# A change to a kernel

A Trainium2 kernel in raw Bass. Each change is traced through the code before it is run; then its result is given, and at the end why.

## The inputs

From the reference program:

~~~python
kernel_name = 'mk_conv_preact_d4_conv_nchw512_r2_dc5b54'
~~~

The reference program's inputs, by name, type and shape:

~~~text
x: float32 [32, 256, 28, 28]
L0_conv_gate_w: float32 [8, 256]
L0_conv_gate_b: float32 [8]
L0_conv_expert_w: float32 [8, 256, 256]
L1_conv_dw_w: float32 [256, 1, 3, 3]
L1_conv_dw_b: float32 [256]
L1_conv_bn1_g: float32 [256]
L1_conv_bn1_b: float32 [256]
L1_conv_bn1_m: float32 [256]
L1_conv_bn1_v: float32 [256]
L1_conv_pw_w: float32 [256, 256, 1, 1]
L1_conv_pw_b: float32 [256]
L1_conv_bn2_g: float32 [256]
L1_conv_bn2_b: float32 [256]
L1_conv_bn2_m: float32 [256]
L1_conv_bn2_v: float32 [256]
L2_conv_Wqkv: float32 [256, 768]
L2_conv_bqkv: float32 [768]
L2_conv_Wln: float32 [256, 256]
L2_conv_bln: float32 [256]
~~~

## The kernel

This version passes the check below. Parts that the changes do not touch are left out, as marked.

~~~python
from contextlib import ExitStack
import concourse.bass as bass
from concourse import mybir
ALU = mybir.AluOpType
ACT = mybir.ActivationFunctionType
F32 = mybir.dt.float32
F32R = mybir.dt.float32r
BF16 = mybir.dt.bfloat16
AX = mybir.AxisListType
P = 128
IMAGES = 32
C = 256
J = C // P
H = W = 28
HW = H * W
HALF = HW // 2
EXPERTS = 8
# ... lines 18 to 20 left out
TOK = 112
M = HW // TOK
BOX_ROWS = 3
STRIPS = 4
SUB = P // STRIPS
PACKED = EXPERTS // STRIPS
GATE_STEPS = 15
XW = HW + 2
UNROLL = 2
STAGES = 7
# ... lines 31 to 38 left out
QUARTER = HW // STRIPS
GN_SQ, GN_VAR, GN_R, GN_DONE = 1, 2, 3, 4
class Image:
# ... lines 42 to 47 left out
    def times(self, per, more=0):
        if self.pair is None:
            return per * self.offset + more
        return self.pair * (per * UNROLL) + (per * self.offset + more)
    @property
    def odd(self):
# ... lines 54 to 61 left out
    def first(self):
# ... lines 63 to 66 left out
class Count:
    def __init__(self, sem, per=1):
        self.sem, self.per = sem, per
    def at(self, image, count=None):
        return image.times(self.per, self.per if count is None else count)
class DmaCount:
    def __init__(self, sems):
        self.sems = sems
    def of(self, image):
        return self.sems[image.odd]
    def at(self, image):
        turn = 16 * (image.offset // 2 + 1)
        return turn if image.pair is None else image.pair * 16 + turn
def build(nc, x, gate_wT, gate_b, expert_rows, mix_pattern, dw_w, channel_params, pw_wT, w_qk, b_qk, w_vT, w_ln, group_mean, ident, out):
    with ExitStack() as ctx:
        def sb(name, shape, dt=F32):
            return ctx.enter_context(nc.sbuf_tensor(name, shape, dt))
        def sem(name):
            return ctx.enter_context(nc.semaphore(name))
        def sig(name, per=1):
            return Count(sem(name), per)
# ... lines 88 to 104 left out
        bn_scale = sb("bn_scale", [P, 2, J])
        bn_shift = sb("bn_shift", [P, 2, J])
        bn_tmp = sb("bn_tmp", [P, 2, J])
        qk_mean = sb("qk_mean", [P, J, 2])
        bqk_mean = sb("bqk_mean", [1, 2])
# ... lines 110 to 117 stand in the diff
        h = sb("h", [P, 2, J, HW])
        x2 = sb("x2", [P, 2, J, HW])
        xn2 = sb("xn2", [P, J, HW])
        xn2_parts = sb("xn2_parts", [P, 2, J, HW], F32R)
        q2 = sb("q2", [P, J, HW])
# ... lines 123 to 125 left out
        q4 = fourth[:, 0:J * HW].rearrange("p (j n) -> p j n", j=J)
        junk = sb("junk", [P, M * C], BF16)
# ... lines 128 to 130 left out
        hq_parts = sb("hq_parts", [P, 2, J, HW], F32R)
        h_parts, q_parts = hq_parts, hq_parts
        x3 = sb("x3", [P, J, HW])
# ... lines 134 to 137 left out
        wv_ln = x2[:, 1].rearrange("p j n -> p (j n)")[:, 0:2 * J * C].rearrange("p (w j n) -> p w j n", w=2, j=J)
# ... lines 139 to 142 left out
        gn_in = sb("gn_in", [P, 4, 4])
        gn_avg = sb("gn_avg", [P, 4, 4])
# ... lines 145 to 148 left out
        gn_r, gn_s = gn_rs[:, 0], gn_rs[:, 1]
# ... lines 150 to 153 left out
        zz = sb("zz", [P, 2, EXPERTS, EXPERTS])
        excess = sb("excess", [P, EXPERTS])
        support = sb("support", [P, 2, EXPERTS])
        tau = sb("tau", [P, 4])
# ... lines 158 to 164 stand in the diff
        ymask = sb("ymask", [P, J])
        k_sum = sb("k_sum", [TOK, M])
        k_eps = sb("k_eps", [TOK, M])
        k_rec = sb("k_rec", [TOK, M])
# ... lines 169 to 174 left out
        conv_ps = ctx.enter_context(nc.psum_tensor("conv_ps", [P, 4, 512], F32))
        tile_ps = ctx.enter_context(nc.psum_tensor("tile_ps", [P, 3, 512], F32))
        small_ps = ctx.enter_context(nc.psum_tensor("small_ps", [P, 512], F32))
        held = {name: sem(f"held_{name}") for name in ("dve", "pool", "sp")}
        def hold(eng, name):
            eng.sem_inc(held[name], 1)
# ... lines 181 to 185 left out
        setup_pe = sem("setup_pe")
        setup_pool = sem("setup_pool")
        bias_moved = sem("bias_moved")
        x_loaded = DmaCount([sem("x_loaded_even"), sem("x_loaded_odd")])
# ... lines 190 to 196 stand in the diff
        mean_column = sig("mean_column")
# ... lines 198 to 204 stand in the diff
        dw_step = [sig(f"dw_step{j}", TAPS) for j in range(J)]
        h_ready = sig("h_ready", J)
        h_over_sum = sig("h_over_sum", J)
        hmask_step = sig("hmask_step")
# ... lines 209 to 212 left out
        y_over_sum = sig("y_over_sum", J)
# ... lines 214 to 253 left out
        x_dram = x.rearrange("b (j p) h w -> b p j (h w)", p=P)
        out_dram = out.rearrange("b (j p) h w -> b p j (h w)", p=P)
        def half(j):
            return slice(j * P, (j + 1) * P)
        def split(tile):
            return tile.rearrange("p (a n) -> p a n", a=2)
# ... lines 260 to 264 left out
        def x3_of(E):
            return x1[:, E.odd] if E.pair is None and E.offset == IMAGES - 1 else x3[:]
        def image_rows(tile):
            return tile.rearrange("p (h w) -> p h w", w=W)
        def conv_banks(j):
            return conv_ps[:, 2 * j:2 * j + 2, 0:HALF]
        def run(eng, step):
            first, last = 8, IMAGES - 2
            for t in range(-1, first):
                step(Image(None, t))
            with eng.Fori(first // UNROLL, last // UNROLL) as pair:
# ... lines 276 to 282 left out
        gate_loads = [
            (gmean[:], group_mean),
            (gate_w_sb[:], gate_wT.rearrange("(j p) k -> p j k", p=P)),
            (gate_b_sb[:], gate_b[None, :].to_broadcast([P, EXPERTS])),
# ... lines 287 to 294 left out
            (dw_sb[:], dw_w.rearrange("(j p) a b c -> p j (a b c)", p=P)),
            (idn[:], ident),
            (pw_raw, pw_wT.rearrange("(j p) o -> p j o", p=P)),
        ]
# ... lines 299 to 305 stand in the diff
                sp.dma_start(dst, src).then_inc(w_loaded, 16)
            for g in range(PACKED):
                for s in range(STRIPS):
                    sp.dma_start(expert_sb[:, g, s, :], expert_rows[:, g, s, :]).then_inc(experts_loaded, 16)
            def step(t):
                Z, E, F = t + 1, t - 4, t - 5
                if Z.active and (Z.pair is not None or Z.offset > 0):
# ... lines 313 to 319 stand in the diff
                    sp.dma_start(out_dram[E.times(1)], x3[:]).then_inc(stored.of(E), 16)
                if F.in_tail:
                    for j in range(J):
                        sp.wait_ge(tail_step.sem, tail_step.at(F - (IMAGES - TAIL), 5 * (j + 1)))
                        sp.dma_start(out_dram[F.offset][:, j, :], x3_of(F)[:, j, :]).then_inc(tail_stored, 16)
            run(sp, step)
            sp.wait_ge(tail_stored, 16 * J * TAIL)
            for last in (Image(None, IMAGES - TAIL - 2), Image(None, IMAGES - TAIL - 1)):
                sp.wait_ge(stored.of(last), stored.at(last))
                for rows in rows_added:
                    sp.wait_ge(rows.of(last), rows.at(last))
        @block.tensor
        def _(pe):
            def setup():
                pe.wait_ge(w_loaded, LOADED)
                for i in range(J):
                    for d in range(J):
                        mm = nc.tensor.matmul(tile_ps[:, 0, i * C:(i + 1) * C], wvT_sb[:, d, half(i)],
                                              wln_sb[:, d, :], start=(d == 0), stop=(d == J - 1))
                mm.then_inc(setup_pe, 1)
                for o in range(J):
                    for d in range(J):
                        mm = nc.tensor.matmul(tile_ps[:, 1, o:o + 1], wln_sb[:, d, half(o)], bv_col[:, d:d + 1],
# ... lines 343 to 346 left out
                for d in range(J):
                    mm = nc.tensor.matmul(tile_ps[:, 2, 0:C], bv_col[:, d:d + 1].to_broadcast([P, P]), wln_sb[:, d, :],
                                          start=(d == 0), stop=(d == J - 1))
                mm.then_inc(setup_pe, 1)
# ... lines 351 to 360 left out
            def group_means(Z, A, C_, E):
                if A.active:
                    pe.wait_ge(gate_step.sem, gate_step.at(A, 4))
                elif A.started:
# ... lines 365 to 370 stand in the diff
                        pe.wait_ge(gn_sums[layer].sem, gn_sums[layer].at(img))
                nc.tensor.matmul(small_ps[:, 0:16], gmean[:], gn_in[:].rearrange("p l n -> p (l n)"), start=True,
                                 stop=True).then_inc(gn_mm.sem, 1)
            def gate_logits(A):
                pe.wait_ge(gn_read.sem, gn_read.at(A))
                pe.wait_ge(gate_step.sem, gate_step.at(A, 3))
                for j in range(J):
                    mm = nc.tensor.matmul(small_ps[:, 0:EXPERTS], ones[:], gate_in[:, j, :], start=(j == 0),
                                          stop=(j == J - 1))
                mm.then_inc(gate_mm.sem, 1)
            def conv_tile(j, parts, first=True, last=True):
                for i, (wt, act) in enumerate(parts):
                    for a in range(2):
                        mm = nc.tensor.matmul(conv_ps[:, 2 * j + a, 0:HALF], wt[:, half(j)],
                                              act[:, a * HALF:(a + 1) * HALF],
                                              start=(first and i == 0), stop=(last and i == len(parts) - 1),
                                              skip_group_check=True)
                return mm
            def by_parts(wt, act):
                return [(wt[:, u, i, :], act[:, v, i, :]) for i in range(J) for u, v in ((0, 0), (0, 1), (1, 0))]
            def to_tokens(b, bank, source):
                for s, m in enumerate(PAIRS[b]):
                    for i in range(J):
                        mm = nc.tensor.transpose(tile_ps[0:TOK, bank, s * C + i * P:s * C + (i + 1) * P],
                                                 source[:, i, m * TOK:(m + 1) * TOK], idn[:])
                return mm
            def key_sums(D):
# ... lines 398 to 401 left out
                for n in range(2 * M):
                    m, strip = n % M, n % STRIPS
                    weight, keys, cols = (k_rec[:, m:m + 1], k2, slice(0, C)) if n < M else (k_rec2[:, m:m + 1], k4, slice(C, 2 * C))
                    mm = nc.tensor.matmul(tile_ps[strip * SUB:(strip + 1) * SUB, KSUM_BANK, cols],
                                          weight.to_broadcast([TOK, SUB]), keys[:, m, :], start=(m < STRIPS),
                                          stop=(m + STRIPS >= M), skip_group_check=True)
                mm.then_inc(ksum_mm.sem, 1)
            def key_norms(E):
                pe.wait_ge(ksum_read.sem, ksum_read.at(E))
                for c in range(J):
                    mm = nc.tensor.matmul(tile_ps[:, KSUM_BANK, c:c + 1], k_rows[:, 1, half(c)], ones[:, 0:1], start=True,
                                          stop=True, skip_group_check=True)
                mm.then_inc(knorm_mm.sem, 1)
            def attention_weights(E):
                pe.wait_ge(kx_lo.sem, kx_lo.at(E))
                pe.wait_ge(ksum_read.sem, ksum_read.at(E))
                for c in range(J):
                    dst = tile_ps[:, ATTN_BANK, c * C:(c + 1) * C]
                    nc.tensor.matmul(dst, k_rows[:, 0, half(c)], bv_ln[:], start=True, stop=False)
                    for i in range(J):
                        for u, v in ((0, 0), (0, 1), (1, 0)):
                            mm = nc.tensor.matmul(dst, kx_parts[:, u, i, half(c)], w_out[:, v, i, :], start=False,
                                                  stop=(i == J - 1 and u == 1))
                mm.then_inc(attn_w_mm.sem, 1)
            def value_out(B, D, E, F, j):
                wait_free((B, x1_ready, j + 1), (D, y_ready, j + 1), (E, q2_ready, j + 1))
                conv_tile(j, by_parts(w_out, xn2_parts), last=False).then_inc(value_mm.sem, 1)
            def attention_out(E, j):
                pe.wait_ge(attn_lo.sem, attn_lo.at(E))
                pe.wait_ge(q_lo.sem, q_lo.at(E))
                conv_tile(j, by_parts(attn_parts, q_parts), first=False).then_inc(attn_mm.sem, 1)
# ... lines 433 to 437 left out
            def keys(D):
                pe.wait_ge(xn2_lo.sem, xn2_lo.at(D))
                before = [[(D - 1, attn_lo, J)], [(D - 1, kx_lo, 1)], [(D - 1, knorm_read, 1)], [(D, k2_ready, 2)]]
                for b in range(4):
                    wait_free(*before[b])
                    for s, m in enumerate(PAIRS[b]):
                        dst = tile_ps[0:TOK, K_BANK[b], s * C:(s + 1) * C]
                        nc.tensor.matmul(dst, ones16[:], bqk16[:, C:2 * C], start=True, stop=False)
                        for i in range(J):
                            for u, v in ((0, 0), (0, 1), (1, 0)):
                                mm = nc.tensor.matmul(dst, xn2_parts[:, u, i, m * TOK:(m + 1) * TOK],
                                                      wqk[:, v, i, C:2 * C], start=False, stop=(i == J - 1 and u == 1))
                    mm.then_inc(k_mm.sem, 1)
# ... lines 451 to 454 left out
            def query_sums(D):
                pe.wait_ge(q4_ready.sem, q4_ready.at(D))
                pe.wait_ge(xT_ready.sem, xT_ready.at(D, 4))
                for j in range(J):
                    for s in range(STRIPS):
                        mm = nc.tensor.matmul(tile_ps[s * SUB:(s + 1) * SUB, Q4_BANK, 0:QUARTER], ones[:, 0:SUB],
                                              q4[:, j, s * QUARTER:(s + 1) * QUARTER], start=(j == 0), stop=(j == J - 1),
                                              skip_group_check=True)
                mm.then_inc(q4_sum.sem, 1)
            def query_scales(D):
                pe.wait_ge(alpha_step.sem, alpha_step.at(D))
                pe.wait_ge(xT_ready.sem, xT_ready.at(D, 6))
                for a in range(2):
                    for s in range(2):
                        row = (2 * a + s) * SUB
                        mm = nc.tensor.matmul(tile_ps[:, ALPHA_BANK[a], s * QUARTER:(s + 1) * QUARTER],
                                              idn[:, row:row + 1].to_broadcast([P, P]), q_alpha[:, 1, :], start=True,
                                              stop=True)
                    mm.then_inc(alpha_mm.sem, 1)
# ... lines 474 to 479 left out
            def mix_experts(A):
                pe.wait_ge(experts_loaded, EXPERTS_LOADED)
                pe.wait_ge(gate_step.sem, gate_step.at(A))
                for g in range(PACKED):
                    for s in range(STRIPS):
                        mm = nc.tensor.matmul(small_ps[s * SUB:(s + 1) * SUB, :], mix_w[:, g, :], expert_sb[:, g, s, :],
# ... lines 486 to 502 stand in the diff
                pe.wait_ge(xT_ready.sem, xT_ready.at(D))
                for i in range(J):
                    for m in range(M):
                        mm = nc.tensor.matmul(tile_ps[:, KX_BANK, i * C:(i + 1) * C], xT[:, m, half(i)], k2[:, m, :],
                                              start=(m == 0), stop=(m == M - 1))
                mm.then_inc(kx_mm.sem, 1)
            def step(t):
                Z, A, B, C_, D, E, F = (t + 1 - n for n in range(STAGES))
                if E.active:
                    value_out(B, D, E, F, 0)
                    key_norms(E)
                    attention_weights(E)
                    value_out(B, D, E, F, 1)
                if A.active:
                    gate_logits(A)
                if t.first:
# ... lines 519 to 535 left out
                if t.first:
# ... lines 537 to 541 left out
                if t.pair is not None or t.offset < IMAGES + STAGES - 3:
                    group_means(Z, A, C_, E)
            run(pe, step)
        @block.vector
        def _(dve):
# ... lines 547 to 551 left out
            def parts_of(dst, source):
                did(nc.vector.tensor_copy(dst[:, 0], source))
                did(nc.vector.tensor_tensor(dst[:, 1], source, dst[:, 0].bitcast(F32), ALU.subtract))
            dve.wait_ge(gate_loaded, GATE_LOADED)
            def setup_weights():
                dve.wait_ge(w_loaded, LOADED)
                for j in range(J):
                    for s in range(2):
                        cols = slice(s * C, (s + 1) * C)
                        did(nc.vector.tensor_reduce(qk_mean[:, j, s:s + 1], wqk_raw[:, j, cols], AX.X, ALU.add))
                        did(nc.vector.tensor_scalar(qk_mean[:, j, s:s + 1], qk_mean[:, j, s:s + 1], 1.0 / C, None, ALU.mult))
                        did(nc.vector.tensor_scalar(wqk_raw[:, j, cols], wqk_raw[:, j, cols], qk_mean[:, j, s:s + 1], None,
                                                    ALU.subtract))
                for s in range(2):
                    cols = slice(s * C, (s + 1) * C)
                    did(nc.vector.tensor_reduce(bqk_mean[:, s:s + 1], bqk_row[:, cols], AX.X, ALU.add))
                    did(nc.vector.tensor_scalar(bqk_mean[:, s:s + 1], bqk_mean[:, s:s + 1], 1.0 / C, None, ALU.mult))
                    did(nc.vector.tensor_scalar(bqk_row[:, cols], bqk_row[:, cols], bqk_mean[:, s:s + 1], None,
                                                ALU.subtract))
                did(nc.vector.tensor_copy(bqk_parts[:, 0, :], bqk_row))
                did(nc.vector.tensor_tensor(bqk_rest[:, 0, :], bqk_row, bqk_parts[:, 0, :], ALU.subtract))
# ... lines 573 to 592 left out
            def variances(A):
# ... lines 594 to 598 left out
                nc.vector.tensor_tensor(gn_sq[:], mean, mean, ALU.mult).then_inc(gn.sem, 1)
                dve.wait_ge(gn.sem, gn.at(A, GN_SQ))
                nc.vector.scalar_tensor_tensor(gn_var[:], mean_sq, GN_EPS, gn_sq[:], ALU.add,
                                               ALU.subtract).then_inc(gn.sem, 1)
            def scales_shifts(A):
                dve.wait_ge(gn_sqrt.sem, gn_sqrt.at(A))
                nc.vector.reciprocal(gn_r, gn_sd[:]).then_inc(gn.sem, 1)
                dve.wait_ge(gn.sem, gn.at(A, GN_R))
                nc.vector.scalar_tensor_tensor(gn_s, gn_avg[:, :, 0:2], -1.0, gn_r, ALU.mult,
                                               ALU.mult).then_inc(gn.sem, 1)
            def box_scale(A, F):
# ... lines 610 to 612 left out
                nc.vector.tensor_scalar(box_rs[:], gn_rs[:, :, 3, :], 1.0 / TAPS, None, ALU.mult).then_inc(box_scaled.sem, 1)
            def gate_logits(A):
                s = gate_step
                dve.wait_ge(gn.sem, gn.at(A))
                nc.vector.scalar_tensor_tensor(pooled[:, 0, :], gn_in[:, 0, 0:2], 1.0 / HW, gn_r[:, 0, :], ALU.mult,
                                               ALU.mult).then_inc(s.sem, 1)
                dve.wait_ge(s.sem, s.at(A, 1))
                nc.vector.tensor_tensor(pooled[:, 1, :], pooled[:, 0, :], gn_s[:, 0, :], ALU.add).then_inc(s.sem, 1)
                dve.wait_ge(s.sem, s.at(A, 2))
                nc.vector.tensor_tensor(gate_in[:], gate_w_sb[:],
                                        pooled[:, 1, :].unsqueeze(2).to_broadcast([P, J, EXPERTS]),
                                        ALU.mult).then_inc(s.sem, 1)
            def sparsemax(A):
                s = gate_step
                dve.wait_ge(gate_mm.sem, gate_mm.at(A))
                nc.vector.tensor_tensor(z[:], small_ps[:, 0:EXPERTS], gate_b_sb[:], ALU.add).then_inc(s.sem, 1)
                dve.wait_ge(s.sem, s.at(A, 4))
                nc.vector.tensor_tensor(zz[:, 0], z[:].unsqueeze(1).to_broadcast([P, EXPERTS, EXPERTS]),
                                        z[:].unsqueeze(2).to_broadcast([P, EXPERTS, EXPERTS]),
                                        ALU.subtract).then_inc(s.sem, 1)
# ... lines 633 to 635 left out
                nc.vector.tensor_reduce(excess[:], zz[:, 1], AX.X, ALU.add).then_inc(s.sem, 1)
                dve.wait_ge(s.sem, s.at(A, 7))
                nc.vector.tensor_scalar(support[:, 0, :], excess[:], 1.0, None, ALU.is_lt).then_inc(s.sem, 1)
                nc.vector.scalar_tensor_tensor(support[:, 1, :], excess[:], 1.0, z[:], ALU.is_lt,
                                               ALU.mult).then_inc(s.sem, 1)
                dve.wait_ge(s.sem, s.at(A, 9))
                nc.vector.tensor_reduce(tau[:, 0:2], support[:], AX.X, ALU.add).then_inc(s.sem, 1)
# ... lines 643 to 645 left out
                nc.vector.scalar_tensor_tensor(tau[:, 3:4], tau[:, 1:2], 1.0, tau[:, 2:3], ALU.subtract,
                                               ALU.mult).then_inc(s.sem, 1)
                dve.wait_ge(s.sem, s.at(A, 12))
                nc.vector.scalar_tensor_tensor(gate[:], z[:], tau[:, 3:4], mix_const[:, 0:EXPERTS], ALU.subtract,
                                               ALU.mult).then_inc(s.sem, 1)
                dve.wait_ge(s.sem, s.at(A, 13))
                nc.vector.tensor_reduce(gate_own[:], gate[:].rearrange("p (g k) -> p g k", g=PACKED), AX.X,
                                        ALU.add).then_inc(s.sem, 1)
# ... lines 654 to 657 left out
                nc.vector.scalar_tensor_tensor(mix_w[:], gate_own[:].unsqueeze(2).to_broadcast([P, PACKED, SUB]), zeros[:],
                                               mix_const[:, EXPERTS:].unsqueeze(1).to_broadcast([P, PACKED, SUB]),
                                               ALU.max, ALU.mult).then_inc(s.sem, 1)
            def depthwise(B, turns):
                for j, tap in TAP_TURNS[turns]:
                    if tap == 0:
                        dve.wait_ge(xpad_ready.sem, xpad_ready.at(B, j + 1))
                        if (B - 2).active:
                            dve.wait_ge(h_lo.sem, h_lo.at(B - 2))
                    acc = h[:, B.odd, j, :].rearrange("p (h w) -> p h w", w=W)
                    view = xpad[:, j, tap // 3:tap // 3 + H, tap % 3:tap % 3 + W]
                    scalar = dw_sb[:, j, tap:tap + 1]
                    if tap == 0:
                        dve.wait_ge(w_loaded, LOADED)
                        ins = nc.vector.tensor_scalar(acc, view, scalar, None, ALU.mult)
                    else:
                        dve.wait_ge(dw_step[j].sem, dw_step[j].at(B, tap))
                        ins = nc.vector.scalar_tensor_tensor(acc, view, scalar, acc, ALU.mult, ALU.add)
                    ins.then_inc(dw_step[j].sem, 1)
            def h_mask(C_):
                dve.wait_ge(h_over_sum.sem, h_over_sum.at(C_))
# ... lines 679 to 681 left out
            def h_low(C_):
                for j in range(J):
                    dve.wait_ge(h_hi.sem, h_hi.at(C_, j + 1))
                    nc.vector.scalar_tensor_tensor(h_parts[:, 1, j, :], h[:, C_.odd, j, :], hmask[:, j:j + 1],
                                                   h_parts[:, 0, j, :].bitcast(F32), ALU.mult,
                                                   ALU.subtract).then_inc(h_lo.sem, 1)
            def make_x2(C_):
                dve.wait_ge(y_ready.sem, y_ready.at(C_))
                dve.wait_ge(y_over_sum.sem, y_over_sum.at(C_))
                nc.vector.tensor_scalar(ymask[:], y_over[:], 0.0, None, ALU.is_gt).then_inc(ymask_step.sem, 1)
                dve.wait_ge(ymask_step.sem, ymask_step.at(C_))
                for j in range(J):
# ... lines 694 to 699 stand in the diff
                for j in range(J):
# ... lines 701 to 707 stand in the diff
                    dve.wait_ge(stored.of(E - 1), stored.at(E - 1))
                for j in range(J):
                    if (E - 1).active:
                        dve.wait_ge(x3pad_ready.sem, x3pad_ready.at(E - 1, j + 1))
                    dve.wait_ge(attn_mm.sem, attn_mm.at(E, j + 1))
                    nc.vector.scalar_tensor_tensor(split(x3_of(E)[:, j, :]), conv_banks(j), b_out[:, j:j + 1],
                                                   split(x2[:, E.odd, j, :]), ALU.add, ALU.add,
                                                   accum_out=gn_in[:, 3, j:j + 1]).then_inc(x3_ready.sem, 1)
            def box_in_tail(F):
                s, turn = tail_step, F - (IMAGES - TAIL)
                for rows in rows_added:
                    last = Image(None, IMAGES - TAIL - 1)
                    dve.wait_ge(rows.of(last), rows.at(last))
                for j in range(J):
# ... lines 722 to 724 left out
                    nc.vector.tensor_tensor(rows[:, 1:1 + H, :], pad[:, 1:1 + H, 0:W], inner, ALU.add).then_inc(s.sem, 1)
                    dve.wait_ge(s.sem, s.at(turn, done + 1))
                    nc.vector.tensor_tensor(rows[:, 1:1 + H, :], rows[:, 1:1 + H, :], pad[:, 1:1 + H, 2:2 + W],
                                            ALU.add).then_inc(s.sem, 1)
                    dve.wait_ge(s.sem, s.at(turn, done + 2))
                    nc.vector.tensor_tensor(inner, rows[:, 0:H, :], rows[:, 1:1 + H, :], ALU.add).then_inc(s.sem, 1)
                    dve.wait_ge(s.sem, s.at(turn, done + 3))
                    nc.vector.tensor_tensor(inner, inner, rows[:, 2:2 + H, :], ALU.add).then_inc(s.sem, 1)
                    dve.wait_ge(s.sem, s.at(turn, done + 4))
                    nc.vector.tensor_tensor(image_rows(out), image_rows(out), inner, ALU.add).then_inc(s.sem, 1)
            def box_row_sums(F):
                dve.wait_ge(x3pad_ready.sem, x3pad_ready.at(F))
                dve.wait_ge(setup_pool, SETUP_POOL)
                if (F - 1).active:
                    for rows in rows_added:
                        dve.wait_ge(rows.of(F - 1), rows.at(F - 1))
                nc.vector.tensor_tensor(*row_operands(0), ALU.add).then_inc(row_step.sem, 1)
                dve.wait_ge(row_step.sem, row_step.at(F, 1))
                nc.vector.tensor_tensor(*row_operands(1), ALU.add).then_inc(row_step.sem, 1)
            def q_low(E):
                for j in range(J):
                    dve.wait_ge(q_hi.sem, q_hi.at(E, j + 1))
                    nc.vector.tensor_tensor(q_parts[:, 1, j, :], q2[:, j, :], q_parts[:, 0, j, :].bitcast(F32),
                                            ALU.subtract).then_inc(q_lo.sem, 1)
# ... lines 749 to 753 left out
            def attention_weights_low(E):
                dve.wait_ge(attn_hi.sem, attn_hi.at(E))
                for c in range(J):
                    nc.vector.scalar_tensor_tensor(attn_parts[:, 1, c, :], tile_ps[:, ATTN_BANK, c * C:(c + 1) * C],
                                                   k_inv[:, 1, c:c + 1], attn_parts[:, 0, c, :].bitcast(F32),
                                                   ALU.mult, ALU.subtract).then_inc(attn_lo.sem, 1)
            def x2_low(D):
                for j in range(J):
                    dve.wait_ge(xn2_hi.sem, xn2_hi.at(D, j + 1))
                    nc.vector.tensor_tensor(xn2_parts[:, 1, j, :], xn2[:, j, :], xn2_parts[:, 0, j, :].bitcast(F32),
                                            ALU.subtract).then_inc(xn2_lo.sem, 1)
            def reciprocal_sums(D):
                dve.wait_ge(k2_ready.sem, k2_ready.at(D))
                nc.vector.tensor_scalar(k_eps[:], k_sum[:], DIV_EPS, None, ALU.add).then_inc(rec_step.sem, 1)
# ... lines 768 to 772 left out
                nc.vector.tensor_tensor(k_rec2[:], k_rec[:], k_rec[:], ALU.mult).then_inc(rec_step.sem, 1)
            def q_scales(D):
                dve.wait_ge(q_root.sem, q_root.at(D))
                nc.vector.tensor_scalar(q_alpha[:, 0, :], q_norm[:], NORM_EPS * DIV_EPS, float(HW) ** 0.5, ALU.max,
                                        ALU.mult).then_inc(alpha_step.sem, 1)
# ... lines 778 to 781 left out
            def scale_q(D):
                for a in range(2):
                    dve.wait_ge(alpha_mm.sem, alpha_mm.at(D, a + 1))
                    tokens = q2[:, :, a * HALF:(a + 1) * HALF]
                    nc.vector.tensor_tensor(tokens, tokens, tile_ps[:, ALPHA_BANK[a], 0:HALF].unsqueeze(1).to_broadcast([P, J, HALF]),
                                            ALU.mult).then_inc(qa_ready.sem, 1)
            def kx_low(E):
                dve.wait_ge(kx_hi.sem, kx_hi.at(E))
                nc.vector.tensor_tensor(kx_parts[:, 1], tile_ps[:, KX_BANK, :].rearrange("p (i c) -> p i c", i=J),
                                        kx_parts[:, 0].bitcast(F32), ALU.subtract).then_inc(kx_lo.sem, 1)
            def step(t):
                Z, A, B, C_, D, E, F = (t + 1 - n for n in range(STAGES))
# ... lines 794 to 802 left out
                    q_low(E)
                if B.active:
                    depthwise(B, slice(0, 1))
                if E.active:
# ... lines 807 to 812 stand in the diff
                    x2_low(D)
                if E.active:
                    make_x3(E)
                if B.active:
                    depthwise(B, slice(1, 3))
                if C_.active:
                    h_mask(C_)
                if F.in_tail:
                    box_in_tail(F)
                elif F.active:
# ... lines 823 to 828 stand in the diff
                    depthwise(B, slice(3, 12))
                if D.active:
                    q_scales(D)
                if C_.active:
                    make_x2(C_)
                if B.active and not D.active:
                    depthwise(B, slice(12, None))
# ... lines 836 to 839 left out
                if B.active and D.active:
                    depthwise(B, slice(12, None))
# ... lines 842 to 845 left out
        def _(act):
# ... lines 847 to 860 left out
            def sum_squares(layer, img, source, ready):
                for j in range(J):
                    act.wait_ge(ready.sem, ready.at(img, j + 1))
                    nc.scalar.activation(junk[:, j * HW:(j + 1) * HW], source[:, j, :], ACT.Square,
                                         accum_out=gn_in[:, layer, 2 + j:3 + j]).then_inc(gn_sums[layer].sem, 1)
            def normalise(A, layer, outs, source, signal):
                act.wait_ge(gn.sem, gn.at(A))
                for j in range(J):
                    nc.scalar.activation(outs[j], source[j], ACT.Identity, bias=gn_s[:, layer, j:j + 1],
                                         scale=gn_r[:, layer, j:j + 1]).then_inc(signal.sem, 1)
            def normalise_x2(A, D):
# ... lines 872 to 874 left out
                normalise(A, 2, [xn2[:, j, :] for j in range(J)], [x2[:, D.odd, j, :] for j in range(J)], xn2_ready)
            def normalise_x3(F):
# ... lines 877 to 880 left out
                act.wait_ge(box_scaled.sem, box_scaled.at(F))
                for j in range(J):
                    nc.scalar.activation(x3pad[:, j, 1:1 + H, 1:1 + W], image_rows(x3_of(F)[:, j, :]),
                                         ACT.Identity, bias=box_rs[:, 1, j:j + 1],
# ... lines 885 to 910 stand in the diff
                elif (D - 1).active:
                    act.wait_ge(attn_mm.sem, attn_mm.at(D - 1))
                act.wait_ge(qa_ready.sem, qa_ready.at(D))
                for j in range(J):
                    nc.scalar.copy(q_parts[:, 0, j, :], q2[:, j, :]).then_inc(q_hi.sem, 1)
            def copy_tokens(D, tiles):
# ... lines 917 to 919 left out
                for m in tiles:
                    act.wait_ge(xT_mm.sem, xT_mm.at(D, m // 2 + 1))
                    nc.scalar.activation(xT[:, m, :], tile_ps[0:TOK, XT_BANK[m // 2], m % 2 * C:(m % 2 + 1) * C],
                                         ACT.Identity, scale=k_rec[:, m:m + 1]).then_inc(xT_ready.sem, 1)
            def key_rows(E):
# ... lines 925 to 927 left out
                nc.scalar.copy(k_rows[:], tile_ps[:, KSUM_BANK, :].rearrange("p (a c) -> p a c", a=2)).then_inc(ksum_read.sem, 1)
            def key_norms(E):
                act.wait_ge(knorm_mm.sem, knorm_mm.at(E))
                nc.scalar.activation(k_norm[:], tile_ps[:, KSUM_BANK, 0:J], ACT.Sqrt, scale=1.0 / SUB).then_inc(knorm_read.sem, 1)
            def fourth_powers(D):
                act.wait_ge(k2_ready.sem, k2_ready.at(D))
                act.wait_ge(q4_sum.sem, q4_sum.at(D))
                nc.scalar.activation(k4[:], k2[:], ACT.Square).then_inc(k4_ready.sem, 1)
            def attention_weights_high(E):
                act.wait_ge(attn_w_mm.sem, attn_w_mm.at(E))
                act.wait_ge(kinv_step.sem, kinv_step.at(E))
                for c in range(J):
                    nc.scalar.activation(attn_parts[:, 0, c, :], tile_ps[:, ATTN_BANK, c * C:(c + 1) * C],
                                         ACT.Identity, scale=k_inv[:, 1, c:c + 1]).then_inc(attn_hi.sem, 1)
            def x2_high(D):
# ... lines 943 to 945 left out
                for j in range(J):
                    nc.scalar.copy(xn2_parts[:, 0, j, :], xn2[:, j, :]).then_inc(xn2_hi.sem, 1)
            def relu_h(B, j):
                act.wait_ge(dw_step[j].sem, dw_step[j].at(B))
                nc.scalar.activation(h[:, B.odd, j, :], h[:, B.odd, j, :], ACT.Relu, bias=bn_shift[:, 0, j:j + 1],
                                     scale=bn_scale[:, 0, j:j + 1]).then_inc(h_ready.sem, 1)
# ... lines 952 to 960 stand in the diff
                if (C_ - 2).active:
                    act.wait_ge(attn_mm.sem, attn_mm.at(C_ - 2))
                for j in range(J):
                    nc.scalar.activation(h_parts[:, 0, j, :], h[:, C_.odd, j, :], ACT.Identity,
                                         scale=hmask[:, j:j + 1]).then_inc(h_hi.sem, 1)
# ... lines 966 to 974 stand in the diff
                    act.wait_ge(x3_ready.sem, x3_ready.at(C_ - 2))
                act.wait_ge(pw_mm.sem, pw_mm.at(C_, j + 1))
                nc.scalar.activation(split(x2[:, C_.odd, j, :]), conv_banks(j), ACT.Relu,
                                     bias=bn_shift[:, 1, j:j + 1],
                                     scale=bn_scale[:, 1, j:j + 1]).then_inc(y_ready.sem, 1)
            def square_k(D, m):
# ... lines 981 to 984 left out
                nc.scalar.activation(k2[:, m, :], tile_ps[0:TOK, K_BANK[m // 2], m % 2 * C:(m % 2 + 1) * C], ACT.Square,
                                     accum_out=k_sum[:, m:m + 1]).then_inc(k2_ready.sem, 1)
            def square_q(D):
                if (D - 1).active:
                    act.wait_ge(q_lo.sem, q_lo.at(D - 1))
                for j in range(J):
                    act.wait_ge(q_mm.sem, q_mm.at(D, j + 1))
                    nc.scalar.activation(split(q2[:, j, :]), conv_banks(j), ACT.Square,
                                         bias=bq_col[:, j:j + 1]).then_inc(q2_ready.sem, 1)
            def fourth_powers_q(D):
                if (D - 1).active:
                    act.wait_ge(ksum_mm.sem, ksum_mm.at(D - 1))
                for j in range(J):
                    act.wait_ge(q2_ready.sem, q2_ready.at(D, j + 1))
                    nc.scalar.activation(q4[:, j, :], q2[:, j, :], ACT.Square).then_inc(q4_ready.sem, 1)
# ... lines 1000 to 1004 left out
            def kx_high(E):
# ... lines 1006 to 1008 left out
                nc.scalar.copy(kx_parts[:, 0], tile_ps[:, KX_BANK, :].rearrange("p (i c) -> p i c", i=J)
                               ).then_inc(kx_hi.sem, 1)
            def step(t):
                Z, A, B, C_, D, E, F = (t + 1 - n for n in range(STAGES))
# ... lines 1013 to 1035 left out
                if C_.active:
                    sum_over_h(C_, 1)
                    h_high(C_)
                if t.first:
                    setup()
# ... lines 1041 to 1048 stand in the diff
                    fourth_powers_q(D)
                if C_.active:
                    relu_y(C_, 0)
                    sum_over_y(C_, 0)
                    relu_y(C_, 1)
# ... lines 1054 to 1057 left out
                if E.active:
                    junk_free((Z, gn_sums[0]))
                    sum_squares(3, E, x3_of(E), x3_ready)
                if D.active:
                    fourth_powers(D)
                if C_.active:
                    junk_free((E, gn_sums[3]), (Z, gn_sums[0]))
# ... lines 1065 to 1070 stand in the diff
                if D.active:
                    q_high(C_, D)
                    kx_high(D)
            run(act, step)
        @block.gpsimd
        def _(pool):
# ... lines 1077 to 1083 left out
            nc.gpsimd.memset(gn_in[:], 0.0).then_inc(setup_pool, 1)
            nc.gpsimd.memset(below[:, 0:1], -DW_BELOW).then_inc(setup_pool, 1)
            nc.gpsimd.memset(below[:, 1:2], -PW_BELOW).then_inc(setup_pool, 1)
            def normalise_x1(A, B, C_):
# ... lines 1088 to 1090 left out
                    for count in dw_step:
                        pool.wait_ge(count.sem, count.at(C_))
                hold(pool, "pool")
                for j in range(J):
                    nc.gpsimd.tensor_scalar(xpad[:, j, 1:1 + H, 1:1 + W],
# ... lines 1096 to 1101 stand in the diff
                for n in range(BOX_ROWS):
                    if n:
                        pool.wait_ge(rows_added[n - 1].of(F), rows_added[n - 1].at(F))
                    hold(pool, "pool")
                    rows = row_sums[:, :, n:n + H, :].rearrange("p j h w -> p j (h w)")
                    pool.dma_start(out_dram[F.times(1)], rows, accum_op=ALU.add).then_inc(rows_added[n].of(F), 16)
            def step(t):
                Z, A, B, C_, D, E, F = (t + 1 - n for n in range(STAGES))
                if B.active:
# ... lines 1111 to 1116 stand in the diff
SETUP_DVE = SETUP_BN + 10 + 2 + 2 + 2 + 3
SETUP_CENTRED = 12 + 6
SETUP_POOL = 10
K_BANK, XT_BANK, KX_BANK = [0, 1, 2, 0], [1, 2, 0, 1], 1
Q4_BANK, ALPHA_BANK, KSUM_BANK, ATTN_BANK = 2, [0, 2], 2, 0
def kernel(x, L0_conv_gate_w, L0_conv_gate_b, L0_conv_expert_w, L1_conv_dw_w, L1_conv_dw_b, L1_conv_bn1_g,
# ... lines 1123 to 1128 left out
    group_mean = ((c[:, None] // GROUP) == (c[None, :] // GROUP)).astype(np.float32) / (GROUP * HW)
# ... lines 1130 to 1160 left out
~~~

## The check

Each version is built for the chip and then run in the instruction-level simulator with its race detector on. The run must end, and the outputs must be finite and agree with the reference within bounds. A version can fail by a data race, a semaphore race, a deadlock, NaN or inf, wrong values, a read of memory that it has not written, or a refusal by the build. The simulator fills memory that was never written with NaN and refuses most reads of bytes that still belong to an earlier tile.

## Change 1, to the kernel above

~~~diff
--- before.py
+++ after.py
@@ -110,8 +110,9 @@
         bq_col = sb("bq_col", [P, J])
         b_out = sb("b_out", [P, J])
         bv_ln = sb("bv_ln", [P, C])
-        x0 = sb("x0", [P, 2, J, XW])
-        mixed = sb("mixed", [P, J * C])
+        x0 = sb("x0", [P, 2, J, HW])
+        x0_parts = sb("x0_parts", [P, 2, J, XW], F32R)
+        mixed_parts = sb("mixed_parts", [P, 2, J * C], F32R)
         mix_w = sb("mix_w", [P, PACKED, SUB])
         x1 = sb("x1", [P, 2, J, HW])
         xpad = sb("xpad", [P, J, PH, PW])
@@ -158,7 +159,7 @@
         gate = sb("gate", [P, EXPERTS])
         gate_own = sb("gate_own", [P, PACKED])
         below = sb("below", [P, 2])
-        over = sb("over", [P, 2, J, HW], BF16)
+        over = sb("over", [P, 2, HW], BF16)
         h_over = sb("h_over", [P, J])
         hmask = sb("hmask", [P, J])
         y_over = sb("y_over", [P, J])
@@ -190,7 +191,7 @@
         stored = DmaCount([sem("stored_even"), sem("stored_odd")])
         rows_added = [DmaCount([sem(f"rows{n}_added_even"), sem(f"rows{n}_added_odd")]) for n in range(BOX_ROWS)]
         gn = sig("gn", GN_DONE)
-        gn_sums = [sig(f"gn_sums{n}", 2 * J if n == 0 else J) for n in range(4)]
+        gn_sums = [sig(f"gn_sums{n}", J) for n in range(4)]
         gn_mm = sig("gn_mm")
         gn_read = sig("gn_read")
         gn_sqrt = sig("gn_sqrt")
@@ -198,7 +199,11 @@
         gate_step = sig("gate_step", GATE_STEPS)
         gate_mm = sig("gate_mm")
         mix_mm = sig("mix_mm")
-        mixed_ready = sig("mixed_ready", J)
+        mixed_hi = sig("mixed_hi", J)
+        mixed_lo = sig("mixed_lo", J)
+        mean_low = sig("mean_low")
+        x0_hi = sig("x0_hi", J)
+        x0_lo = sig("x0_lo", J)
         conv0_mm = sig("conv0_mm", J)
         x1_ready = sig("x1_ready", J)
         xpad_ready = sig("xpad_ready", J)
@@ -299,7 +304,7 @@
         GATE_LOADED, LOADED, EXPERTS_LOADED = 16 * len(gate_loads), 16 * len(loads), 16 * PACKED * STRIPS
         @block.sync
         def _(sp):
-            sp.dma_start(x0[:, 0, :, 0:HW], x_dram[0]).then_inc(x_loaded.sems[0], 16)
+            sp.dma_start(x0[:, 0], x_dram[0]).then_inc(x_loaded.sems[0], 16)
             for dst, src in gate_loads:
                 sp.dma_start(dst, src).then_inc(gate_loaded, 16)
             for dst, src in loads:
@@ -313,7 +318,7 @@
                     if (Z - 2).active:
                         sp.wait_ge(x1_ready.sem, x1_ready.at(Z - 2))
                         hold(sp, "sp")
-                    sp.dma_start(x0[:, Z.odd, :, 0:HW], x_dram[Z.times(1)]).then_inc(x_loaded.of(Z), 16)
+                    sp.dma_start(x0[:, Z.odd], x_dram[Z.times(1)]).then_inc(x_loaded.of(Z), 16)
                 if E.active and not E.in_tail:
                     sp.wait_ge(x3_ready.sem, x3_ready.at(E))
                     hold(sp, "sp")
@@ -365,6 +370,7 @@
                     pe.wait_ge(gn_read.sem, gn_read.at(A))
                 if Z.active:
                     pe.wait_ge(gn_sums[0].sem, gn_sums[0].at(Z))
+                    pe.wait_ge(x0_hi.sem, x0_hi.at(Z))
                 for img, layer, made in ((A, 1, x1_ready), (C_, 2, x2_ready), (E, 3, x3_ready)):
                     if img.active:
                         pe.wait_ge(made.sem, made.at(img))
@@ -486,17 +492,20 @@
                                               start=(g == 0), stop=(g == PACKED - 1), skip_group_check=True)
                 mm.then_inc(mix_mm.sem, 1)
             def mixed_conv(A):
-                pe.wait_ge(mean_column.sem, mean_column.at(A))
-                pe.wait_ge(mixed_ready.sem, mixed_ready.at(A))
+                pe.wait_ge(mean_low.sem, mean_low.at(A))
+                pe.wait_ge(x0_lo.sem, x0_lo.at(A))
+                pe.wait_ge(mixed_lo.sem, mixed_lo.at(A))
                 for j in range(J):
                     wait_free((A - 2, y_ready, j + 1), (A - 1, x1_ready, j + 1))
-                    for i in range(J):
-                        for a in range(2):
-                            more = a
-                            mm = nc.tensor.matmul(conv_ps[:, 2 * j + a, 0:HALF + more],
-                                                  mixed[:, i * C + j * P:i * C + (j + 1) * P],
-                                                  x0[:, A.odd, i, a * HALF:(a + 1) * HALF + more],
-                                                  start=(i == 0), stop=(i == J - 1), skip_group_check=True)
+                    for n, (u, v) in enumerate(((0, 0), (0, 1), (1, 0))):
+                        for i in range(J):
+                            for a in range(2):
+                                width = HALF + 2 * a
+                                mm = nc.tensor.matmul(conv_ps[:, 2 * j + a, 0:width],
+                                                      mixed_parts[:, u, i * C + j * P:i * C + (j + 1) * P],
+                                                      x0_parts[:, v, i, a * HALF:a * HALF + width],
+                                                      start=(n == 0 and i == 0), stop=(u == 1 and i == J - 1),
+                                                      skip_group_check=True)
                     mm.then_inc(conv0_mm.sem, 1)
             def keys_x(D):
                 pe.wait_ge(k2_ready.sem, k2_ready.at(D))
@@ -694,6 +703,17 @@
                     y = x2[:, C_.odd, j, :]
                     nc.vector.scalar_tensor_tensor(y, y, ymask[:, j:j + 1], x1[:, C_.odd, j, :], ALU.mult, ALU.add,
                                                    accum_out=gn_in[:, 2, j:j + 1]).then_inc(x2_ready.sem, 1)
+            def mean_lows(A):
+                dve.wait_ge(mean_column.sem, mean_column.at(A))
+                nc.vector.tensor_tensor(x0_parts[:, 1, :, HW:XW], gn_avg[:, 0, 0:2].unsqueeze(2).to_broadcast([P, J, 2]),
+                                        x0_parts[:, 0, :, HW:XW].bitcast(F32), ALU.subtract).then_inc(mean_low.sem, 1)
+            def mixed_low(A):
+                for i in range(J):
+                    dve.wait_ge(mixed_hi.sem, mixed_hi.at(A, i + 1))
+                    cols = slice(i * C, (i + 1) * C)
+                    nc.vector.scalar_tensor_tensor(mixed_parts[:, 1, cols], small_ps[:, cols], gn_r[:, 0, i:i + 1],
+                                                   mixed_parts[:, 0, cols].bitcast(F32), ALU.mult,
+                                                   ALU.subtract).then_inc(mixed_lo.sem, 1)
             def make_x1(A):
                 if (A - 2).active:
                     dve.wait_ge(x2_ready.sem, x2_ready.at(A - 2))
@@ -701,7 +721,7 @@
                     dve.wait_ge(conv0_mm.sem, conv0_mm.at(A, j + 1))
                     shift = conv_ps[:, 2 * j + 1, HALF:HALF + 1]
                     nc.vector.scalar_tensor_tensor(split(x1[:, A.odd, j, :]), conv_banks(j), shift,
-                                                   split(x0[:, A.odd, j, 0:HW]), ALU.subtract, ALU.add,
+                                                   split(x0[:, A.odd, j, :]), ALU.subtract, ALU.add,
                                                    accum_out=gn_in[:, 1, j:j + 1]).then_inc(x1_ready.sem, 1)
             def make_x3(E):
                 if (E - 1).active and not (E - 1).in_tail:
@@ -807,6 +827,7 @@
                     attention_weights_low(E)
                 if A.active:
                     sparsemax(A)
+                    mean_lows(A)
                 if t.first:
                     setup_weights()
                 if D.active:
@@ -823,6 +844,8 @@
                     box_row_sums(F)
                 if C_.active:
                     h_low(C_)
+                if A.active:
+                    mixed_low(A)
                 if D.active:
                     reciprocal_sums(D)
                 if B.active:
@@ -885,26 +908,32 @@
                                          scale=box_rs[:, 0, j:j + 1]).then_inc(x3pad_ready.sem, 1)
             def mean_columns(A):
                 act.wait_ge(gn_read.sem, gn_read.at(A))
-                nc.scalar.copy(x0[:, A.odd, :, HW], gn_avg[:, 0, 0:2]).then_inc(mean_column.sem, 1)
+                if (A - 1).active:
+                    act.wait_ge(conv0_mm.sem, conv0_mm.at(A - 1))
+                nc.scalar.copy(x0_parts[:, 0, :, HW:XW], gn_avg[:, 0, 0:2].unsqueeze(2).to_broadcast([P, J, 2])
+                               ).then_inc(mean_column.sem, 1)
             def scaled_mix(A):
                 act.wait_ge(gn.sem, gn.at(A))
                 act.wait_ge(mix_mm.sem, mix_mm.at(A))
                 if (A - 1).active:
                     act.wait_ge(conv0_mm.sem, conv0_mm.at(A - 1))
                 for i in range(J):
-                    nc.scalar.activation(mixed[:, i * C:(i + 1) * C], small_ps[:, i * C:(i + 1) * C], ACT.Identity,
-                                         scale=gn_r[:, 0, i:i + 1]).then_inc(mixed_ready.sem, 1)
-            def x0_sum(Z, n):
-                func, first = ((ACT.Square, 2), (ACT.Identity, 0))[n // J]
-                j = n % J
-                if n == 0:
+                    nc.scalar.activation(mixed_parts[:, 0, i * C:(i + 1) * C], small_ps[:, i * C:(i + 1) * C], ACT.Identity,
+                                         scale=gn_r[:, 0, i:i + 1]).then_inc(mixed_hi.sem, 1)
+            def x0_squares(Z, j):
+                if j == 0:
                     act.wait_ge(x_loaded.of(Z), x_loaded.at(Z))
                     if (Z - 1).active:
                         act.wait_ge(gate_step.sem, gate_step.at(Z - 1, 1))
-                if n >= J:
-                    act.wait_ge(gn_sums[0].sem, gn_sums[0].at(Z, n - J + 1))
-                nc.scalar.activation(junk[:, j * HW:(j + 1) * HW], x0[:, Z.odd, j, 0:HW], func,
-                                     accum_out=gn_in[:, 0, first + j:first + j + 1]).then_inc(gn_sums[0].sem, 1)
+                nc.scalar.activation(junk[:, j * HW:(j + 1) * HW], x0[:, Z.odd, j, :], ACT.Square,
+                                     accum_out=gn_in[:, 0, 2 + j:3 + j]).then_inc(gn_sums[0].sem, 1)
+            def x0_high(Z):
+                act.wait_ge(x_loaded.of(Z), x_loaded.at(Z))
+                if (Z - 1).active:
+                    act.wait_ge(conv0_mm.sem, conv0_mm.at(Z - 1))
+                for j in range(J):
+                    nc.scalar.activation(x0_parts[:, 0, j, 0:HW], x0[:, Z.odd, j, :], ACT.Identity,
+                                         accum_out=gn_in[:, 0, j:j + 1]).then_inc(x0_hi.sem, 1)
             def q_high(C_, D):
                 if C_.active:
                     act.wait_ge(pw_mm.sem, pw_mm.at(C_))
@@ -952,9 +981,10 @@
             def sum_over_h(B, j):
                 if (B - 1).active:
                     act.wait_ge(hmask_step.sem, hmask_step.at(B - 1))
-                    act.wait_ge(h_over_sum.sem, h_over_sum.at(B - 1, j + 1))
+                if j or (B - 1).active:
+                    act.wait_ge(h_over_sum.sem, h_over_sum.at(B, j))
                 act.wait_ge(h_ready.sem, h_ready.at(B, j + 1))
-                nc.scalar.activation(over[:, 0, j, :], h[:, B.odd, j, :], ACT.Relu, bias=below[:, 0:1],
+                nc.scalar.activation(over[:, 0, :], h[:, B.odd, j, :], ACT.Relu, bias=below[:, 0:1],
                                      accum_out=h_over[:, j:j + 1]).then_inc(h_over_sum.sem, 1)
             def h_high(C_):
                 act.wait_ge(hmask_step.sem, hmask_step.at(C_))
@@ -966,9 +996,10 @@
             def sum_over_y(C_, j):
                 if (C_ - 1).active:
                     act.wait_ge(ymask_step.sem, ymask_step.at(C_ - 1))
-                    act.wait_ge(y_over_sum.sem, y_over_sum.at(C_ - 1, j + 1))
+                if j or (C_ - 1).active:
+                    act.wait_ge(y_over_sum.sem, y_over_sum.at(C_, j))
                 act.wait_ge(y_ready.sem, y_ready.at(C_, j + 1))
-                nc.scalar.activation(over[:, 1, j, :], x2[:, C_.odd, j, :], ACT.Relu, bias=below[:, 1:2],
+                nc.scalar.activation(over[:, 1, :], x2[:, C_.odd, j, :], ACT.Relu, bias=below[:, 1:2],
                                      accum_out=y_over[:, j:j + 1]).then_inc(y_over_sum.sem, 1)
             def relu_y(C_, j):
                 if (C_ - 2).active:
@@ -1041,8 +1072,8 @@
                 for m in range(M):
                     if D.active:
                         square_k(D, m)
-                    if Z.active and 0 < m <= 2 * J:
-                        x0_sum(Z, m - 1)
+                    if Z.active and 0 < m <= J:
+                        x0_squares(Z, m - 1)
                 if D.active:
                     square_q(D)
                     copy_tokens(D, range(6))
@@ -1065,6 +1096,8 @@
                     sum_squares(2, C_, x2[:, C_.odd], x2_ready)
                 if t.first:
                     act.wait_ge(setup_dve, SETUP_DVE)
+                if Z.active:
+                    x0_high(Z)
                 if A.active:
                     junk_free((C_, gn_sums[2]), (Z, gn_sums[0]))
                     sum_squares(1, A, x1[:, A.odd], x1_ready)
@@ -1096,6 +1129,13 @@
                                             x1[:, B.odd, j, :].rearrange("p (h w) -> p h w", w=W),
                                             gn_r[:, 1, j:j + 1], gn_s[:, 1, j:j + 1], ALU.mult,
                                             ALU.add).then_inc(xpad_ready.sem, 1)
+            def x0_low(Z):
+                for j in range(J):
+                    pool.wait_ge(x0_hi.sem, x0_hi.at(Z, j + 1))
+                    if j == 0:
+                        hold(pool, "pool")
+                    nc.gpsimd.tensor_tensor(x0_parts[:, 1, j, 0:HW], x0[:, Z.odd, j, :], x0_parts[:, 0, j, 0:HW].bitcast(F32),
+                                            ALU.subtract).then_inc(x0_lo.sem, 1)
             def add_rows(F):
                 pool.wait_ge(row_step.sem, row_step.at(F))
                 pool.wait_ge(stored.of(F), stored.at(F))
@@ -1111,6 +1151,8 @@
                     normalise_x1(A, B, C_)
                 if F.active and not F.in_tail:
                     add_rows(F)
+                if Z.active:
+                    x0_low(Z)
             run(pool, step)
 SETUP_PARTS = 12 + 6 + 5
 SETUP_BN = SETUP_PARTS + 2
~~~

### Trace

1. Hunks in order.
- SBUF: `x0` loses two columns (XW 786 to HW 784); new `x0_parts` [P,2,J,786] F32R; `mixed` becomes `mixed_parts` [P,2,512] F32R.
- `over` shrinks to [P,2,HW] bf16.
- `gn_sums[0]` counts 2 per image, was 4.
- New semaphores `mixed_hi`, `mixed_lo`, `mean_low`, `x0_hi`, `x0_lo`; `mixed_ready` removed.
- Both x loads write `x0[:, slot]` whole.
- `group_means` also waits on `x0_hi.at(Z)`.
- `mixed_conv`: three passes over the parts, widths 392 and 394, three new waits.
- VectorE gains `mean_lows`, `mixed_low` (reads `small_ps`); `make_x1` slice renamed; both calls added to `step`.
- ScalarE: `mean_columns` and `scaled_mix` write high parts; `x0_sum` splits into `x0_squares` and `x0_high`.
- `sum_over_h`, `sum_over_y` share one row each, new self-waits.
- ScalarE `step`: squares at m = 1, 2; `x0_high(Z)` late.
- GpSimd gains `x0_low(Z)`.

2. Space. Per partition: `x0_parts` +12576 B, `mixed_parts` +2048 B, `x0` −32 B, `over` −3136 B, net +11456 B. Several allocations are left out, so no total can be formed. Four more semaphores are small against the 256 on the core, of which some are reserved.

3. Operands. `x0_low` touches SBUF only, legal on GpSimd; whether GpSimd may write F32R, the Trainium skill does not say. `mixed_low` has one PSUM input, `small_ps[:, cols]`. Matmul a=1 reads columns 392..785 of 786 and writes 394 of 512 columns. Start is set at n=0, i=0 for each bank 2j+a, stop at n=2, i=1. Column 392 of bank 2j+1 is still the `shift`.

4. `over`. `h_over_sum.at(B, j)` is 2·B + j. Image 0, j=0: no wait, first write. Image 0, j=1: waits 1, the j=0 write. Image 5, j=0: waits 10, both writes of image 4. Image 31, j=1: waits 63. Each write follows the previous one by semaphore; `y_over_sum` counts identically.

5. `x0_parts` rows. `x0_high(Z)` waits `conv0_mm.at(Z - 1)`, covering the matmuls that read both parts. `x0_low(Z)` waits `x0_hi.at(Z, j + 1)`, so it inherits that. Could `x0_high(Z)` overwrite the high part while `x0_low(Z - 1)` reads it? `mixed_conv(Z - 1)` waits `x0_lo.at(A)` before raising `conv0_mm`, which closes it. The reload of `x0` waits `x1_ready.at(Z - 2)`, which follows `conv0_mm`, then `x0_lo`, then `x0_hi` of that image.

6. `gn_in[:, 0, 0:2]`. `x0_high` has no `gate_step.at(Z - 1, 1)` wait of its own. `conv0_mm(Z - 1)` follows `mixed_lo`, `mixed_hi`, `mix_mm`, and `gate_step.at(A)` = all 15 steps, so the read in VectorE `gate_logits` is complete. The previous `group_means` read precedes `gn_read`, which `mean_columns` waits on, upstream of `mean_low` and `conv0_mm`. The reader `group_means` waits `gn_sums[0].at(Z)` = 2(Z+1) and `x0_hi.at(Z)` = 2(Z+1). `junk_free` is left out; if it uses `.at(img)` it follows the new count.

7. Mean columns 784..785. `mean_columns(A)` waits `conv0_mm.at(A - 1)`; `mean_lows` waits `mean_column.at(A)`; the matmul waits `mean_low.at(A)`. Both columns of both parts are written before the first read. `mean_lows` reads `gn_avg[:, 0, 0:2]`; its next writer (left out) follows the next `group_means`, which waits `x1_ready.at(A)`, downstream of `mean_low`. Ordered on the printed lines.

8. `small_ps`, TensorE side. The tensor is [P,512] fp32, 2 KiB, one bank. `mixed_low(A)` is a new reader. The next TensorE write is `group_means`, waiting `x1_ready.at(A)`, which follows `conv0_mm(A)` and `mixed_lo.at(A)`. For A=31 the layer-1 wait still applies. No write overtakes the read.

9. `small_ps`, ScalarE against VectorE. `scaled_mix` issues two activations with no wait between them: i=0 reads `small_ps[:, 0:256]` and raises `mixed_hi` to 2A+1; i=1 reads `small_ps[:, 256:512]` and raises it to 2A+2. `mixed_low` at i=0 runs `dve.wait_ge(mixed_hi.sem, mixed_hi.at(A, i + 1))`, that is 2A+1: 1 for image 0, 21 for image 10, 63 for image 31. It then reads `small_ps[:, 0:256]` on all 128 partitions. Is that read ordered against ScalarE's i=1 read? VectorE knows only of the first increment. ScalarE's second activation waits on nothing from `mixed_low`. An earlier VectorE wait might cover it: at t=0 only Z=1 and A=0 are active, and the printed VectorE sequence is `sparsemax`, `mean_lows`, possibly `setup_weights`, `x2_low` skipped, then `mixed_low`. `mean_lows` waits on `mean_column`, one ScalarE copy, not on `mixed_hi` reaching 2. The placement of `scaled_mix` in the ScalarE step is left out. The Trainium skill, "PSUM — Partial Sum Buffer", states that two engines on one bank and quadrant at once collide, reads against reads included and at disjoint columns too, and that guarding must go by bank. The comparable printed pairs guard the whole bank: `attention_weights_low` waits `attn_hi.at(E)`, the full count J, and `kx_low` follows a single copy. Here the wait is one increment short, so two engines hold unordered reads of the same bank.

10. A counter-case. `copy_tokens` and `scale_q` read different banks per turn, with TensorE waits on `xT_ready` between them, so they show no tolerated overlap of this kind.

11. Cycles. At t=−1, `x0_high(0)` needs only `x_loaded`; `x0_low(0)` follows; `group_means` proceeds. At a middle step, `x0_high(Z)` waits `conv0_mm(A)`, needing `mixed_lo(A)`, needing `scaled_mix(A)`, which must stand earlier in the ScalarE step (left out). `mixed_low(A)` sits after `h_low(C_)`, which needs `h_high(C_)` on ScalarE, itself before `x0_high`. `x0_low(Z)` is last in the GpSimd step; `add_rows(F)` before it needs `row_step` and `stored`, neither downstream of `x0_lo(Z)`. `mean_lows(A)` could block if `mean_columns` stood behind ScalarE work needing later VectorE steps; those lines are left out. No printed cycle.

12. Values. High plus low reconstructs `x0`, the mix and the mean; the low·low term is dropped as in `by_parts`. The plain sum now comes from an activation with F32R output.

13. Weighing. Space and the GpSimd F32R write could stop the build, but nothing printed shows it. The shared `over` rows, `x0_parts` and `gn_in` are ordered. The missing order in step 9 is structural, present for every image, and first met at image 0 in step t=0, when `mixed_low` reads `small_ps` after one `mixed_hi` increment while the second activation of `scaled_mix` is unordered on the same bank. The run is expected to stop on a PSUM bank conflict, reported as a data race.

Verdict before the run: it fails with a data race (chance of passing: 30 in 100).

### Result

The version failed with a data race.

~~~text
PsumBankConflict: PSUM bank conflict (core 0): DVE READ(small_ps) and the earlier Activation READ(small_ps) both use PSUM bank 7, partitions 0-31, and nothing orders them: the earlier instruction is Activation instruction #22 and engine DVE is only synchronized with Activation instructions through #21.
Prior Instruction I-6175 : ACT Activation out=[dt.float32r@mixed_parts_set+256:[[1024, 128], [1, 256]]] in=[dt.float32@small_ps_set+256:[[512, 128], [1, 256]], 0, dt.float32@gn_rs_set+1:[[16, 128], [1, 1]], 0] func=ActivationFunctionType.Identity  update:S[mixed_hi]++1
Current Instruction I-4129 : DVE TensorScalarPtr wait:S[mixed_hi]>=3 out=[dt.float32r@mixed_parts_set+512:[[1024, 128], [1, 256]]] in=[dt.float32@small_ps_set:[[512, 128], [1, 256]], dt.float32@gn_rs_set:[[16, 128], [1, 1]], dt.float32@mixed_parts_set:[[1024, 128], [1, 256]]] op0=AluOpType.mult reverse0=False op1=AluOpType.subtract reverse1=False apply_transpose=False is_tensor_scalar_addr=False is_scalar_tensor_tensor=True is_tensor_tensor_scan=False negate_second_output=False  update:S[mixed_lo]++1
~~~

## Trying a fix

Step 9 found it. `S[mixed_hi]>=3` on the DVE instruction is `mixed_hi.at(A, i + 1)` for image 1, i=0, not image 0 as step 9 expected. Activation #22 reads `small_ps_set+256`, the second half; #21 supplied the count of 3. The wait must cover both reads.

~~~diff
--- before.py
+++ after.py
@@ -709,6 +709,6 @@
                                         x0_parts[:, 0, :, HW:XW].bitcast(F32), ALU.subtract).then_inc(mean_low.sem, 1)
             def mixed_low(A):
+                dve.wait_ge(mixed_hi.sem, mixed_hi.at(A))
                 for i in range(J):
-                    dve.wait_ge(mixed_hi.sem, mixed_hi.at(A, i + 1))
                     cols = slice(i * C, (i + 1) * C)
                     nc.vector.scalar_tensor_tensor(mixed_parts[:, 1, cols], small_ps[:, cols], gn_r[:, 0, i:i + 1],
~~~

With `mixed_hi.at(A)`, VectorE waits for 2A+2, so both `scaled_mix` reads of `small_ps` precede `mixed_low`. No cycle arises: the second activation needs nothing from `mixed_low`. Counts and space stay the same. The next bank write still follows `x1_ready` and thus `mixed_lo`. What remains is a hidden second fault, in left-out waits or in the values from the new F32R parts; none shows in the printed lines. Chance of passing: 84 in 100.

The patched version passed the check.

The run confirms that waiting `mixed_hi.at(A)` removes the unordered pair; the patched version was not run on a chip. The patch cures the fault and gives up the overlap of the first `mixed_low` read with the second `scaled_mix` activation, which was the fault itself. The text before the patch says "not image 0 as step 9 expected"; step 9 lists the counts of several images and looks at image 0 only for an order that might cover the pair, and the sentence "first met at image 0" stands in step 13.

## Why change 1 failed

The rule comes from the Trainium skill, "PSUM — Partial Sum Buffer": two engines on one bank and quadrant at the same time collide, read against read and at disjoint columns too. In the printed lines of the passing kernel `scaled_mix` was the only reader of the mix in `small_ps`. On a chip (not run) an overlap in time would, by that page, raise `PSUM_COLLISION` and mostly give the readers wrong data.

The trace in hindsight. Step 9 decided it: it named the pair that the message names, and the bank rule. Step 13 is false in "first met at image 0 in step t=0": the message is for image 1. Its "present for every image" is false too: from image 2 on, VectorE's `h_mask(C_)` and `h_low(C_)`, which stand before `mixed_low(A)`, wait for ScalarE activations issued after `scaled_mix(A)`, and that covers the pair; step 9's treatment of image 0 rested on left-out lines, and some other order, in lines not printed, likely covered the pair there. Steps 2, 6, 7 and 11 also rested on left-out lines. The patched version, differing from the failing one only in that wait, settles the doubts on space, the GpSimd F32R write, cycles and values for build and simulator. No second fault showed.

To carry over. When a change adds an access to PSUM by a second engine, check that it is ordered, before or after, against every access another engine makes to that bank and quadrant, not only the one to the same columns; a per-slice wait inside a loop falls short when the slices share a bank and quadrant and nothing else orders the later accesses.
